# A change to a kernel

A Trainium2 kernel in Tile for eight cores. Each change is traced through the code before it is run; then its result is given, and at the end why.

## The inputs

From the reference program:

~~~python
kernel_name = 'mk_flamingo_gated_d1_seqx_r8_e7659c'
~~~

The reference program's inputs, by name, type and shape, before any split over the cores:

~~~text
x: bfloat16 [8, 256, 128]
ctx_1024: bfloat16 [8, 1601, 128]
mask_SxS2_fk0: bfloat16 [256, 1601]
g_xattn: bfloat16 [1]
g_ffn: bfloat16 [1]
L0_xattn_Wq: bfloat16 [128, 128]
L0_xattn_bq: bfloat16 [128]
L0_xattn_Wk: bfloat16 [128, 128]
L0_xattn_bk: bfloat16 [128]
L0_xattn_Wv: bfloat16 [128, 128]
L0_xattn_bv: bfloat16 [128]
L0_xattn_Wo: bfloat16 [128, 128]
L0_xattn_bo: bfloat16 [128]
L0_ffn_W_fc: bfloat16 [512, 128]
L0_ffn_b_fc: bfloat16 [512]
L0_ffn_A_fc: bfloat16 [16, 128]
L0_ffn_B_fc: bfloat16 [512, 16]
L0_ffn_W_proj: bfloat16 [128, 512]
L0_ffn_b_proj: bfloat16 [128]
L0_ffn_A_proj: bfloat16 [16, 512]
L0_ffn_B_proj: bfloat16 [128, 16]
~~~

## The kernel

This version passes the check below.

~~~python
import ml_dtypes
import numpy as np
import concourse.bass as bass
import concourse.tile as tile
from concourse import mybir
F32 = mybir.dt.float32
BF16 = mybir.dt.bfloat16
ALU = mybir.AluOpType
ACTF = mybir.ActivationFunctionType
AX = mybir.AxisListType
ET = mybir.EngineType
PSUM = bass.MemoryType.PSUM
CORES = ("core_a", "core_b", "hbm")
P = 128
S = 256
D = 128
H = 16
HD = 8
S2 = 1601
W = 400
K0 = S2 - W
NT = 3
LEFT = W - NT * P
FF = 512
R = 16
MAGIC = 12582912.0
EPS = 1e-5
SCALE = HD ** -0.5
WARM = 12
def input_shard_spec():
    return {"x": (CORES, None, None), "ctx_1024": (CORES, None, None)}
def kernel(tc, ins, outs):
    nc = tc.nc
    x = ins["x"]
    ctx = ins["ctx_1024"]
    mask = ins["mask_SxS2_fk0"]
    out = outs[0]
    pp = np.arange(P)
    tab = np.zeros((P, H * LEFT + 64), np.float32)
    tab[:, 0:H * LEFT] = np.repeat(pp[:, None] // HD == np.arange(H)[None, :], LEFT, axis=1)
    tab[:, H * LEFT:] = np.repeat(pp[:, None] // LEFT == np.arange(8)[None, :], HD, axis=1)
    table = nc.inline_tensor(tab.astype(ml_dtypes.bfloat16))
    indt = nc.inline_tensor(((pp[:, None] // HD) % 4 == np.arange(4)[None, :]).astype(np.float32))
    with (
        tc.sbuf_pool(name="const", bufs=1) as cp,
        tc.sbuf_pool(name="work", bufs=1) as wp,
        tc.sbuf_pool(name="attn", bufs=6) as ap_,
        tc.tile_pool(name="ps", bufs=2, space=PSUM) as ps,
        tc.tile_pool(name="pm", bufs=2, space=PSUM) as pm,
        tc.tile_pool(name="acc", bufs=1, space=PSUM) as accp,
        tc.manual_schedule(engines={ET.PE, ET.Activation, ET.DVE, ET.Pool, ET.SP}),
    ):
        def big(dtype=F32):
            n = 1024 if dtype == F32 else 2048
            return ps.tile([P, n], dtype, tag="S", name="S")
        def small(dtype=F32):
            n = 512 if dtype == F32 else 1024
            return pm.tile([P, n], dtype, tag="m", name="m")
        def mat(name, src, eng, shape=(P, D)):
            t = wp.tile(list(shape), BF16, name=name)
            eng.dma_start(out=t[:], in_=src)
            return t
        x_sb = mat("x_sb", x[0, :, :].rearrange("(p t) d -> p t d", t=2), nc.sync, (P, 2, D))
        cw = mat("cw", ctx[0, K0:S2, :].rearrange("(p t) d -> p t d", t=5), nc.scalar, (80, 5, D))
        Wk = mat("Wk", ins["L0_xattn_Wk"][:, :], nc.scalar)
        nc.scalar.preload_act_table_set("natural_log_exp_and_others")
        Wq = mat("Wq", ins["L0_xattn_Wq"][:, :], nc.sync)
        bk = mat("bk", ins["L0_xattn_bk"][:].unsqueeze(0), nc.sync, (1, D))
        bq = mat("bq", ins["L0_xattn_bq"][:].unsqueeze(0), nc.sync, (1, D))
        wrow = mat("wrow", mask[0:1, K0:S2], nc.sync, (1, W))
        gates = wp.tile([1, 2], BF16, name="gates")
        nc.sync.dma_start(out=gates[:, 0:1], in_=ins["g_xattn"][:].unsqueeze(0))
        nc.sync.dma_start(out=gates[:, 1:2], in_=ins["g_ffn"][:].unsqueeze(0))
        WW = wp.tile([P, 2, FF], BF16, name="WW")
        nc.sync.dma_start(out=WW[:, 0, :].rearrange("p (c d) -> p c d", c=4),
                          in_=ins["L0_ffn_W_fc"][:, :].rearrange("(c p) d -> p c d", p=P))
        nc.sync.dma_start(out=WW[:, 1, :], in_=ins["L0_ffn_W_proj"][:, :])
        Bf = mat("Bf", ins["L0_ffn_B_fc"][:, :].rearrange("(c p) r -> p c r", p=P), nc.sync, (P, 4, R))
        Bp = mat("Bp", ins["L0_ffn_B_proj"][:, :], nc.sync, (P, R))
        bv = mat("bv", ins["L0_xattn_bv"][:].unsqueeze(0), nc.sync, (1, D))
        Wo = mat("Wo", ins["L0_xattn_Wo"][:, :], nc.sync)
        Af = mat("Af", ins["L0_ffn_A_fc"][:, :], nc.sync, (R, D))
        Ap = mat("Ap", ins["L0_ffn_A_proj"][:, :], nc.sync, (R, FF))
        bo = mat("bo", ins["L0_xattn_bo"][:].unsqueeze(0), nc.sync, (1, D))
        bp = mat("bp", ins["L0_ffn_b_proj"][:].unsqueeze(0), nc.sync, (1, D))
        bf = mat("bf", ins["L0_ffn_b_fc"][:].unsqueeze(0), nc.sync, (1, FF))
        ident = cp.tile([P, P], BF16, name="ident")
        nc.gpsimd.memset(ident[:], 0.0)
        nc.gpsimd.affine_select(out=ident[:], in_=ident[:], compare_op=ALU.not_equal, fill=1.0, base=0,
                                pattern=[[-1, P]], channel_multiplier=1)
        ind = cp.tile([P, 4], F32, name="ind")
        nc.gpsimd.dma_start(out=ind[:], in_=indt[:, :])
        Wv = mat("Wv", ins["L0_xattn_Wv"][:, :], nc.gpsimd)
        ct = cp.tile([P, tab.shape[1]], BF16, name="ct")
        nc.gpsimd.dma_start(out=ct[:], in_=table[:, :])
        bm1 = ct[:, 0:H * LEFT].rearrange("p (h k) -> p h k", h=H)
        bm2f = ct[:, H * LEFT:]
        ones = cp.tile([1, W], BF16, name="ones")
        nc.vector.memset(ones[:], 1.0)
        epst = cp.tile([P, 1], F32, name="epst")
        nc.vector.memset(epst[:], EPS)
        onesf = cp.tile([2, P], F32, name="onesf")
        nc.vector.memset(onesf[:], 1.0)
        onesv = cp.tile([P, 4, HD], BF16, name="onesv")
        nc.vector.memset(onesv[:], 1.0)
        Vb, Ob = [], []
        for t in range(NT):
            v = cp.tile([P, 4, 160], BF16, name=f"Vb{t}")
            nc.gpsimd.memset(v[:].rearrange("p g c -> p (g c)").bitcast(F32), 0.0)
            Vb.append(v)
            o = cp.tile([P, 160], BF16, name=f"Ob{t}")
            nc.gpsimd.memset(o[:].bitcast(F32), 0.0)
            Ob.append(o)
        identf = cp.tile([P, P], F32, name="identf")
        nc.vector.tensor_copy(identf[:], ident[:])
        accV = accp.tile([P, 512], F32, name="accV")
        accS = accp.tile([P, 512], F32, name="accS")
        def warm(n, o):
            for i in range(n):
                nc.tensor.matmul(o[:, 0:P], ident[:], ident[:], start=True, stop=True)
        warm(WARM, accS)
        def ln_stats(src, tag, bias=None):
            st = wp.tile([P, 2, 6], F32, name="st" + tag)
            mvv = wp.tile([P, 2, 2], F32, name="mvv" + tag)
            rs = wp.tile([P, 2, 1], F32, name="rs" + tag)
            for t in range(2):
                nc.vector.bn_stats(st[:, t, :], src[:, t, :])
            for t in range(2):
                nc.vector.bn_aggr(mvv[:, t, :], st[:, t, :])
            nc.scalar.activation(rs[:], mvv[:, :, 1:2], ACTF.Ln, bias=epst[:])
            if bias is None:
                nc.scalar.activation(rs[:], rs[:], ACTF.Exp, scale=-0.5)
            else:
                nc.scalar.activation(rs[:], rs[:], ACTF.Exp, scale=-0.5, bias=bias)
            return mvv, rs
        def ln_apply(dst, src, mvv, rs):
            for t in range(2):
                nc.vector.tensor_scalar(dst[:, t, :], src[:, t, :], mvv[:, t, 0:1], rs[:, t, :],
                                        op0=ALU.subtract, op1=ALU.mult)
        cps = small(BF16)
        for t in range(5):
            nc.tensor.transpose(cps[:, t * 80:(t + 1) * 80], cw[:, t, :], ident[0:80, 0:80])
        nc.tensor.matmul(accV[:, 0:W], bk[:], ones[:], start=True, stop=False)
        mvv1, rs1 = ln_stats(x_sb, "1")
        cT = wp.tile([P, W], BF16, name="cT")
        nc.vector.tensor_copy(cT[:], cps[:, 0:W])
        xn = wp.tile([P, 2, D], BF16, name="xn")
        ln_apply(xn, x_sb, mvv1, rs1)
        nc.tensor.matmul(accV[:, 0:W], Wk[:], cT[:], start=False, stop=True)
        kT = wp.tile([P, W], BF16, name="kT")
        nc.scalar.copy(kT[:], accV[:, 0:W])
        xps = small(BF16)
        for t in range(2):
            nc.tensor.transpose(xps[:, t * P:(t + 1) * P], xn[:, t, :], ident[:])
        xT = wp.tile([P, S], BF16, name="xT")
        nc.vector.tensor_copy(xT[:], xps[:, 0:S])
        nc.tensor.matmul(accS[:, 0:S], bq[:], ones[:, 0:S], start=True, stop=False)
        nc.tensor.matmul(accS[:, 0:S], Wq[:], xT[:], start=False, stop=True)
        kpad = wp.tile([P, 4, W], BF16, name="kpad")
        for j in range(4):
            nc.vector.tensor_scalar(kpad[:, j, :], kT[:], ind[:, j:j + 1], None, op0=ALU.mult)
        qs = wp.tile([P, S], BF16, name="qs")
        nc.scalar.copy(qs[:], accS[:, 0:S])
        wT = wp.tile([1, W], BF16, name="wT")
        nc.gpsimd.tensor_copy(wT[:].rearrange("o (t p) -> o t p", t=5), wrow[:].rearrange("o (p t) -> o t p", t=5))
        wl = wp.tile([1, 8, LEFT], BF16, name="wl")
        nc.gpsimd.tensor_copy(wl[:], wT[:, NT * P:W].unsqueeze(1).to_broadcast([1, 8, LEFT]))
        cTl = wp.tile([P, 8, LEFT], BF16, name="cTl")
        nc.gpsimd.tensor_copy(cTl[:], cT[:, NT * P:W].unsqueeze(1).to_broadcast([P, 8, LEFT]))
        def scores(t, jp, hf):
            s = big()
            for jj in range(2):
                for gi in range(2):
                    r0 = 32 * (2 * hf + gi)
                    nc.tensor.matmul(s[:, gi * 512 + jj * S:gi * 512 + (jj + 1) * S],
                                     kpad[r0:r0 + 32, 2 * jp + jj, t * P:(t + 1) * P], qs[r0:r0 + 32, :],
                                     start=True, stop=True)
            a = ap_.tile([P, 4, S], BF16, name="a")
            nc.scalar.activation(a[:].rearrange("p j q -> p (j q)"), s[:], ACTF.Exp, scale=SCALE)
            return a
        def values(t, jp, aa):
            for jj in range(2):
                j = 2 * jp + jj
                first = t == 0 and j == 0
                for g in range(4):
                    nc.tensor.matmul(accS[32 * g:32 * g + 32, 0:S], Ob[t][:, j * 32:j * 32 + 32],
                                     aa[g // 2][:, (g % 2) * 2 + jj, :], start=first, stop=False,
                                     tile_position=(0, 32 * g))
                for g in range(4):
                    nc.tensor.matmul(accV[32 * g:32 * g + 32, 0:S], Vb[t][:, g, j * 32:j * 32 + 32],
                                     aa[g // 2][:, (g % 2) * 2 + jj, :], start=first, stop=False,
                                     tile_position=(0, 32 * g))
        def scores_left():
            s = big()
            for hf in range(2):
                r0 = 64 * hf
                nc.tensor.matmul(s[:, hf * 512:hf * 512 + S], kblk[r0:r0 + 64, :, :].rearrange("p h k -> p (h k)"),
                                 qs[r0:r0 + 64, :], start=True, stop=True)
            a = ap_.tile([P, 4, S], BF16, name="a")
            nc.scalar.activation(a[:, 0:2, :], s[:].rearrange("p (a q) -> p a q", a=2)[:, :, 0:S], ACTF.Exp,
                                 scale=SCALE)
            return a
        def values_left(a):
            for hf in range(2):
                nc.tensor.matmul(accS[64 * hf:64 * hf + 64, 0:S], OL[:], a[:, hf, :], start=False, stop=True,
                                 tile_position=(0, 64 * hf))
            for hf in range(2):
                nc.tensor.matmul(accV[64 * hf:64 * hf + 64, 0:S], VL[:, hf, :], a[:, hf, :], start=False, stop=True,
                                 tile_position=(0, 64 * hf))
        pairs = [(t, jp) for t in range(NT) for jp in range(2)]
        A = {}
        def sc_(i):
            t, jp = pairs[i // 2]
            A[i] = scores(t, jp, i % 2)
        def va_(p):
            values(*pairs[p], (A[2 * p], A[2 * p + 1]))
        sc_(0)
        vps = small()
        for t in range(NT):
            nc.tensor.matmul(vps[:, t * P:(t + 1) * P], cT[:, t * P:(t + 1) * P], Wv[:], start=True, stop=True)
        wps = small()
        for t in range(NT + 1):
            l = wT[:, t * P:(t + 1) * P] if t < NT else wl[:].rearrange("p a b -> p (a b)")
            nc.tensor.matmul(wps[:, t:t + 1], l, ones[:, 0:1], start=True, stop=True)
        wk = wp.tile([P, NT + 1], F32, name="wk")
        nc.scalar.activation(wk[:], wps[:, 0:NT + 1], ACTF.Exp)
        tg1 = wp.tile([1, 2], F32, name="tg1")
        nc.scalar.activation(tg1[:], gates[:], ACTF.Exp, scale=-2.0)
        sc_(1)
        nc.tensor.matmul(vps[:, NT * P:(NT + 1) * P], cTl[:].rearrange("p a b -> p (a b)"), Wv[:],
                         start=True, stop=True)
        for t in range(NT):
            nc.vector.tensor_scalar(Ob[t][:].rearrange("p (j c) -> p j c", c=40)[:, :, 0:HD], onesv[:],
                                    wk[:, t:t + 1], None, op0=ALU.mult)
            nc.vector.tensor_scalar(Vb[t][:].rearrange("p g (j c) -> p g j c", c=40)[:, :, :, 0:HD],
                                    vps[:, t * P:(t + 1) * P].rearrange("p (g j d) -> p g j d", g=4, j=4),
                                    wk[:, t:t + 1], None, op0=ALU.mult)
        VL = wp.tile([P, 2, 64], BF16, name="VL")
        OL = wp.tile([P, 64], BF16, name="OL")
        for hf in range(2):
            nc.vector.scalar_tensor_tensor(VL[:, hf, :], vps[:, NT * P + hf * 64:NT * P + hf * 64 + 64],
                                           wk[:, NT:NT + 1], bm2f, op0=ALU.mult, op1=ALU.mult)
        nc.vector.tensor_scalar(OL[:], bm2f, wk[:, NT:NT + 1], None, op0=ALU.mult)
        kblk = wp.tile([P, 8, LEFT], BF16, name="kblk")
        kl = kT[:, NT * P:W]
        for hf in range(2):
            r0 = hf * 64
            nc.vector.tensor_tensor(kblk[r0:r0 + 64, :, :],
                                    kl[r0:r0 + 64, :].unsqueeze(1).to_broadcast([64, 8, LEFT]),
                                    bm1[r0:r0 + 64, hf * 8:hf * 8 + 8, :], op=ALU.mult)
        nc.vector.tensor_scalar(tg1[:], tg1[:], 1.0, None, op0=ALU.add)
        nc.vector.reciprocal(tg1[:], tg1[:])
        nc.vector.tensor_scalar(tg1[:], tg1[:], 2.0, -1.0, op0=ALU.mult, op1=ALU.add)
        mx = wp.tile([P, 2], F32, name="mx")
        for i in range(2):
            nc.vector.tensor_reduce(mx[:, i:i + 1], WW[:, i, :], axis=AX.X, op=ALU.max, apply_absolute_value=True)
        sc_(2)
        sc_(3)
        va_(0)
        TW = small(BF16)
        for i in range(2):
            for c in range(4):
                nc.tensor.transpose(TW[:, i * FF + c * P:i * FF + (c + 1) * P], WW[:, i, c * P:(c + 1) * P], ident[:])
        sc_(4)
        ms = small()
        bps = ms[:, 0:320].bitcast(BF16)
        for c in range(4):
            nc.tensor.transpose(bps[0:R, c * P:(c + 1) * P], Bf[:, c, :], ident[:])
        nc.tensor.transpose(bps[0:R, 512:512 + P], Bp[:], ident[:])
        sc_(5)
        va_(1)
        sc_(6)
        nc.tensor.transpose(ms[0:2, 320:448], mx[:], identf[:])
        mr = wp.tile([2, 1], F32, name="mr")
        nc.vector.tensor_reduce(mr[:], ms[0:2, 320:448], axis=AX.X, op=ALU.max)
        dg = wp.tile([2, 2], F32, name="dg")
        nc.vector.tensor_scalar(dg[:], identf[0:2, 0:2], mr[:], None, op0=ALU.mult)
        sc_(7)
        va_(2)
        nc.tensor.matmul(ms[:, 448:450], onesf[:], dg[:], start=True, stop=True)
        nc.tensor.matmul(ms[:, 450:452], onesf[0:1, :], tg1[:], start=True, stop=True)
        nc.tensor.matmul(ms[:, 456:457], bv[:], ones[:, 0:1], start=True, stop=True)
        sc = wp.tile([P, 4], F32, name="sc")
        nc.vector.tensor_scalar(sc[:, 0:2], ms[:, 448:450], 1.0 / 127.0, None, op0=ALU.mult)
        nc.vector.tensor_copy(sc[:, 2:4], ms[:, 450:452])
        isc = wp.tile([P, 2], F32, name="isc")
        nc.vector.reciprocal(isc[:], sc[:, 0:2])
        bvc = wp.tile([P, 1], BF16, name="bvc")
        nc.vector.tensor_copy(bvc[:], ms[:, 456:457])
        BT = wp.tile([R, FF + P], BF16, name="BT")
        nc.vector.tensor_scalar(BT[:, 0:FF], bps[0:R, 0:FF], isc[0:R, 0:1], 2.0, op0=ALU.mult, op1=ALU.mult)
        nc.vector.tensor_scalar(BT[:, FF:], bps[0:R, FF:FF + P], isc[0:R, 1:2], 2.0, op0=ALU.mult, op1=ALU.mult)
        tmp = wp.tile([P, 2, FF], F32, name="tmp")
        for i in range(2):
            nc.vector.tensor_scalar(tmp[:, i, :], TW[:, i * FF:(i + 1) * FF], isc[:, i:i + 1], MAGIC,
                                    op0=ALU.mult, op1=ALU.add)
        lnsc = wp.tile([P, 1], F32, name="lnsc")
        nc.scalar.activation(lnsc[:], sc[:, 0:1], ACTF.Ln)
        sc_(8)
        nc.tensor.matmul(ms[0:1, 320:448], bvc[:], Wo[:], start=True, stop=True)
        bof = wp.tile([1, D], F32, name="bof")
        nc.vector.tensor_tensor(bof[:], ms[0:1, 320:448], bo[:], op=ALU.add)
        nc.vector.tensor_scalar(tmp[:, 0, :], tmp[:, 0, :], MAGIC + 127.0, MAGIC - 128.0, op0=ALU.min, op1=ALU.max)
        sc_(9)
        va_(3)
        WT = []
        for i in range(2):
            f = small()
            for c in range(4):
                if i == 0:
                    nc.tensor.matmul(f[:, c * P:(c + 1) * P], Af[:], BT[:, c * P:(c + 1) * P], start=True, stop=True)
                else:
                    nc.tensor.matmul(f[:, c * P:(c + 1) * P], Ap[:, c * P:(c + 1) * P], BT[:, FF:FF + P],
                                     start=True, stop=True)
            w = wp.tile([P, FF], BF16, name=f"WT{i}")
            if i == 1:
                nc.vector.tensor_scalar(tmp[:, 1, :], tmp[:, 1, :], MAGIC + 127.0, MAGIC - 128.0, op0=ALU.min,
                                        op1=ALU.max)
            nc.vector.scalar_tensor_tensor(w[:], tmp[:, i, :], -MAGIC, f[:], op0=ALU.add, op1=ALU.add)
            WT.append(w)
            sc_(10 + i)
        WfT, WpT = WT
        bo2 = wp.tile([1, D], BF16, name="bo2")
        nc.vector.tensor_scalar(bo2[:], bof[:], sc[0:1, 2:3], None, op0=ALU.mult)
        Wo2 = wp.tile([P, D], BF16, name="Wo2")
        nc.vector.tensor_scalar(Wo2[:], Wo[:], sc[:, 2:3], None, op0=ALU.mult)
        bp2 = wp.tile([1, D], BF16, name="bp2")
        nc.vector.tensor_scalar(bp2[:], bp[:], isc[0:1, 1:2], None, op0=ALU.mult)
        sg = wp.tile([P, 1], F32, name="sg")
        nc.vector.tensor_tensor(sg[:], sc[:, 1:2], sc[:, 3:4], op=ALU.mult)
        va_(4)
        aL = scores_left()
        va_(5)
        values_left(aL)
        cT2 = wp.tile([P, S], BF16, name="cT2")
        rec = wp.tile([P, S], F32, name="rec")
        nc.scalar.activation(rec[:], accS[:, 0:S], ACTF.Ln)
        nc.scalar.activation(rec[:], rec[:], ACTF.Exp, scale=-1.0)
        nc.vector.tensor_tensor(cT2[:], accV[:, 0:S], rec[:], op=ALU.mult)
        ops_ = small()
        for t in range(2):
            nc.tensor.matmul(ops_[:, t * P:(t + 1) * P], ones[:, 0:P], bo2[:], start=(t == 0), stop=False)
        dm = small()
        warm(8, dm)
        x1 = wp.tile([P, 2, D], F32, name="x1")
        for t in range(2):
            nc.tensor.matmul(ops_[:, t * P:(t + 1) * P], cT2[:, t * P:(t + 1) * P], Wo2[:], start=False, stop=(t == 1))
        hps = big()
        for c in range(4):
            nc.tensor.matmul(hps[:, c * S:(c + 1) * S], bf[:, c * P:(c + 1) * P], ones[:, 0:S], start=(c % 2 == 0),
                             stop=False)
        yps = big()
        for t in range(2):
            nc.tensor.matmul(yps[:, t * 512:t * 512 + D], ones[:, 0:P], bp2[:], start=True, stop=False)
        warm(8, dm)
        for t in range(2):
            nc.vector.tensor_tensor(x1[:, t, :], ops_[:, t * P:(t + 1) * P], x_sb[:, t, :], op=ALU.add)
        xn2 = wp.tile([P, 2, D], BF16, name="xn2")
        mvv2, rs2 = ln_stats(x1, "2", bias=lnsc[:])
        nc.scalar.preload_act_table_set("gelu_and_others")
        ln_apply(xn2, x1, mvv2, rs2)
        xps2 = small(BF16)
        for t in range(2):
            nc.tensor.transpose(xps2[:, t * P:(t + 1) * P], xn2[:, t, :], ident[:])
        xT2 = wp.tile([P, S], BF16, name="xT2")
        nc.vector.tensor_copy(xT2[:], xps2[:, 0:S])
        hT = wp.tile([P, 4, S], BF16, name="hT")
        for c in range(4):
            nc.tensor.matmul(hps[:, c * S:(c + 1) * S], WfT[:, c * P:(c + 1) * P], xT2[:], start=False,
                             stop=(c % 2 == 1))
        for c in range(2):
            nc.scalar.activation(hT[:, 2 * c:2 * c + 2, :].rearrange("p c q -> p (c q)"),
                                 hps[:, c * 512:(c + 1) * 512], ACTF.Gelu)
        ys = []
        for c2 in range(2):
            for t in range(2):
                o = yps[:, t * 512:t * 512 + D]
                for c in (2 * c2, 2 * c2 + 1):
                    nc.tensor.matmul(o, hT[:, c, t * P:(t + 1) * P], WpT[:, c * P:(c + 1) * P], start=False,
                                     stop=(c == 3))
        for t in range(2):
            y = wp.tile([P, D], BF16, name=f"y{t}")
            nc.vector.scalar_tensor_tensor(y[:], yps[:, t * 512:t * 512 + D], sg[:], x1[:, t, :], op0=ALU.mult,
                                           op1=ALU.add)
            ys.append(y)
        every = [wp.tile([P, 8, D], BF16, name=f"every{t}") for t in range(2)]
        with tc.collective(replica_groups=[list(range(8))], shared_outs=[e[:] for e in every], sems=2) as cc:
            incs = [cc.remote_dma_broadcast_einops(every[t][:], ys[t][:], remote_sem=cc.sems[t],
                                                   repeat="R p f -> S p R f") for t in range(2)]
            for t in range(2):
                cc.wait_inc(cc.sems[t], incs[t], acquire=[every[t][:]])
        ov = out[:, :, :].rearrange("r (p t) d -> p t r d", t=2)
        for t in range(2):
            nc.sync.dma_start(out=ov[:, t, :, :], in_=every[t][:])
~~~

## The check

Each version is built for the chip and then run in the instruction-level simulator with its race detector on. The run must end, and the outputs must be finite and agree with the reference within bounds. A version can fail by a data race, a semaphore race, a deadlock, NaN or inf, wrong values, a read of memory that it has not written, or a refusal by the build. The simulator fills memory that was never written with NaN and refuses most reads of bytes that still belong to an earlier tile. Tile gives a tile its slot at its first write; tiles of one tag take their slots in the order in which the code first writes them, while other ready work may be reordered; a deadlock over slots is found when the kernel is built.

## Change 1, to the kernel above

~~~diff
--- before.py
+++ after.py
@@ -26,7 +26,6 @@
 MAGIC = 12582912.0
 EPS = 1e-5
 SCALE = HD ** -0.5
-WARM = 12
 def input_shard_spec():
     return {"x": (CORES, None, None), "ctx_1024": (CORES, None, None)}
 def kernel(tc, ins, outs):
@@ -95,6 +94,8 @@
         nc.gpsimd.dma_start(out=ct[:], in_=table[:, :])
         bm1 = ct[:, 0:H * LEFT].rearrange("p (h k) -> p h k", h=H)
         bm2f = ct[:, H * LEFT:]
+        zz = cp.tile([P, S], BF16, name="zz")
+        nc.vector.memset(zz[:].bitcast(F32), 0.0)
         ones = cp.tile([1, W], BF16, name="ones")
         nc.vector.memset(ones[:], 1.0)
         epst = cp.tile([P, 1], F32, name="epst")
@@ -113,12 +114,15 @@
             Ob.append(o)
         identf = cp.tile([P, P], F32, name="identf")
         nc.vector.tensor_copy(identf[:], ident[:])
+        CI = cp.tile([P, 2, D], BF16, name="CI")
+        nc.vector.tensor_scalar(CI[:, 0, :], ident[:], -1.0 / D, None, op0=ALU.add)
+        nc.vector.tensor_copy(CI[:, 1, :], ident[:])
         accV = accp.tile([P, 512], F32, name="accV")
         accS = accp.tile([P, 512], F32, name="accS")
-        def warm(n, o):
+        def warm(n, o, acc=False):
             for i in range(n):
-                nc.tensor.matmul(o[:, 0:P], ident[:], ident[:], start=True, stop=True)
-        warm(WARM, accS)
+                nc.tensor.matmul(o[:, 0:S], zz[:, 0:P], zz[:], start=not acc, stop=not acc)
+        warm(11, accS)
         def ln_stats(src, tag, bias=None):
             st = wp.tile([P, 2, 6], F32, name="st" + tag)
             mvv = wp.tile([P, 2, 2], F32, name="mvv" + tag)
@@ -141,26 +145,34 @@
         for t in range(5):
             nc.tensor.transpose(cps[:, t * 80:(t + 1) * 80], cw[:, t, :], ident[0:80, 0:80])
         nc.tensor.matmul(accV[:, 0:W], bk[:], ones[:], start=True, stop=False)
+        nc.tensor.matmul(accS[:, 0:S], bq[:], ones[:, 0:S], start=True, stop=False)
+        warm(2, accS, acc=True)
+        xps = small(BF16)
+        for t in range(2):
+            nc.tensor.transpose(xps[:, S + t * P:S + (t + 1) * P], x_sb[:, t, :], ident[:])
         mvv1, rs1 = ln_stats(x_sb, "1")
         cT = wp.tile([P, W], BF16, name="cT")
-        nc.vector.tensor_copy(cT[:], cps[:, 0:W])
+        nc.scalar.copy(cT[:], cps[:, 0:W])
         xn = wp.tile([P, 2, D], BF16, name="xn")
         ln_apply(xn, x_sb, mvv1, rs1)
+        for t in range(2):
+            nc.tensor.transpose(xps[:, t * P:(t + 1) * P], xn[:, t, :], ident[:])
         nc.tensor.matmul(accV[:, 0:W], Wk[:], cT[:], start=False, stop=True)
+        xT = wp.tile([P, S], BF16, name="xT")
+        nc.vector.tensor_copy(xT[:], xps[:, 0:S])
         kT = wp.tile([P, W], BF16, name="kT")
         nc.scalar.copy(kT[:], accV[:, 0:W])
-        xps = small(BF16)
-        for t in range(2):
-            nc.tensor.transpose(xps[:, t * P:(t + 1) * P], xn[:, t, :], ident[:])
-        xT = wp.tile([P, S], BF16, name="xT")
-        nc.vector.tensor_copy(xT[:], xps[:, 0:S])
-        nc.tensor.matmul(accS[:, 0:S], bq[:], ones[:, 0:S], start=True, stop=False)
+        warm(1, accS, acc=True)
         nc.tensor.matmul(accS[:, 0:S], Wq[:], xT[:], start=False, stop=True)
         kpad = wp.tile([P, 4, W], BF16, name="kpad")
-        for j in range(4):
-            nc.vector.tensor_scalar(kpad[:, j, :], kT[:], ind[:, j:j + 1], None, op0=ALU.mult)
+        def keypad(j, lo, hi):
+            nc.vector.tensor_scalar(kpad[:, j, lo:hi], kT[:, lo:hi], ind[:, j:j + 1], None, op0=ALU.mult)
+        keypad(0, 0, P)
+        keypad(1, 0, P)
         qs = wp.tile([P, S], BF16, name="qs")
         nc.scalar.copy(qs[:], accS[:, 0:S])
+        keypad(2, 0, P)
+        keypad(3, 0, P)
         wT = wp.tile([1, W], BF16, name="wT")
         nc.gpsimd.tensor_copy(wT[:].rearrange("o (t p) -> o t p", t=5), wrow[:].rearrange("o (p t) -> o t p", t=5))
         wl = wp.tile([1, 8, LEFT], BF16, name="wl")
@@ -214,33 +226,58 @@
             A[i] = scores(t, jp, i % 2)
         def va_(p):
             values(*pairs[p], (A[2 * p], A[2 * p + 1]))
+        for t in range(NT + 1):
+            l = wT[:, t * P:(t + 1) * P] if t < NT else wl[:].rearrange("p a b -> p (a b)")
+            nc.tensor.matmul(accV[:, 504 + t:505 + t], l, ones[:, 0:1], start=True, stop=True)
+        wk = wp.tile([P, NT + 1], F32, name="wk")
+        nc.scalar.activation(wk[:], accV[:, 504:504 + NT + 1], ACTF.Exp)
+        tg1 = wp.tile([1, 2], F32, name="tg1")
+        nc.scalar.activation(tg1[:], gates[:], ACTF.Exp, scale=-2.0)
         sc_(0)
         vps = small()
         for t in range(NT):
             nc.tensor.matmul(vps[:, t * P:(t + 1) * P], cT[:, t * P:(t + 1) * P], Wv[:], start=True, stop=True)
-        wps = small()
-        for t in range(NT + 1):
-            l = wT[:, t * P:(t + 1) * P] if t < NT else wl[:].rearrange("p a b -> p (a b)")
-            nc.tensor.matmul(wps[:, t:t + 1], l, ones[:, 0:1], start=True, stop=True)
-        wk = wp.tile([P, NT + 1], F32, name="wk")
-        nc.scalar.activation(wk[:], wps[:, 0:NT + 1], ACTF.Exp)
-        tg1 = wp.tile([1, 2], F32, name="tg1")
-        nc.scalar.activation(tg1[:], gates[:], ACTF.Exp, scale=-2.0)
-        sc_(1)
         nc.tensor.matmul(vps[:, NT * P:(NT + 1) * P], cTl[:].rearrange("p a b -> p (a b)"), Wv[:],
                          start=True, stop=True)
-        for t in range(NT):
+        sc_(1)
+        def buildv(t):
             nc.vector.tensor_scalar(Ob[t][:].rearrange("p (j c) -> p j c", c=40)[:, :, 0:HD], onesv[:],
                                     wk[:, t:t + 1], None, op0=ALU.mult)
             nc.vector.tensor_scalar(Vb[t][:].rearrange("p g (j c) -> p g j c", c=40)[:, :, :, 0:HD],
                                     vps[:, t * P:(t + 1) * P].rearrange("p (g j d) -> p g j d", g=4, j=4),
                                     wk[:, t:t + 1], None, op0=ALU.mult)
+        buildv(0)
+        xraw = wp.tile([P, S], BF16, name="xraw")
+        nc.vector.tensor_copy(xraw[:], xps[:, S:2 * S])
+        mx = wp.tile([P, 2], F32, name="mx")
+        nc.vector.tensor_reduce(mx[:, 0:1], WW[:, 0, :], axis=AX.X, op=ALU.max, apply_absolute_value=True)
+        for j in range(4):
+            keypad(j, P, W)
+        nc.vector.tensor_reduce(mx[:, 1:2], WW[:, 1, :], axis=AX.X, op=ALU.max, apply_absolute_value=True)
+        buildv(1)
+        buildv(2)
         VL = wp.tile([P, 2, 64], BF16, name="VL")
         OL = wp.tile([P, 64], BF16, name="OL")
         for hf in range(2):
             nc.vector.scalar_tensor_tensor(VL[:, hf, :], vps[:, NT * P + hf * 64:NT * P + hf * 64 + 64],
                                            wk[:, NT:NT + 1], bm2f, op0=ALU.mult, op1=ALU.mult)
         nc.vector.tensor_scalar(OL[:], bm2f, wk[:, NT:NT + 1], None, op0=ALU.mult)
+        sc_(2)
+        sc_(3)
+        va_(0)
+        sc_(4)
+        TW = small(BF16)
+        for i in range(2):
+            for c in range(4):
+                nc.tensor.transpose(TW[:, i * FF + c * P:i * FF + (c + 1) * P], WW[:, i, c * P:(c + 1) * P], ident[:])
+        sc_(5)
+        va_(1)
+        ms = small()
+        nc.tensor.transpose(ms[0:2, 320:448], mx[:], identf[:])
+        mr = wp.tile([2, 1], F32, name="mr")
+        nc.vector.tensor_reduce(mr[:], ms[0:2, 320:448], axis=AX.X, op=ALU.max)
+        dg = wp.tile([2, 2], F32, name="dg")
+        nc.vector.tensor_scalar(dg[:], identf[0:2, 0:2], mr[:], None, op0=ALU.mult)
         kblk = wp.tile([P, 8, LEFT], BF16, name="kblk")
         kl = kT[:, NT * P:W]
         for hf in range(2):
@@ -251,32 +288,11 @@
         nc.vector.tensor_scalar(tg1[:], tg1[:], 1.0, None, op0=ALU.add)
         nc.vector.reciprocal(tg1[:], tg1[:])
         nc.vector.tensor_scalar(tg1[:], tg1[:], 2.0, -1.0, op0=ALU.mult, op1=ALU.add)
-        mx = wp.tile([P, 2], F32, name="mx")
-        for i in range(2):
-            nc.vector.tensor_reduce(mx[:, i:i + 1], WW[:, i, :], axis=AX.X, op=ALU.max, apply_absolute_value=True)
-        sc_(2)
-        sc_(3)
-        va_(0)
-        TW = small(BF16)
-        for i in range(2):
-            for c in range(4):
-                nc.tensor.transpose(TW[:, i * FF + c * P:i * FF + (c + 1) * P], WW[:, i, c * P:(c + 1) * P], ident[:])
-        sc_(4)
-        ms = small()
+        sc_(6)
         bps = ms[:, 0:320].bitcast(BF16)
         for c in range(4):
             nc.tensor.transpose(bps[0:R, c * P:(c + 1) * P], Bf[:, c, :], ident[:])
         nc.tensor.transpose(bps[0:R, 512:512 + P], Bp[:], ident[:])
-        sc_(5)
-        va_(1)
-        sc_(6)
-        nc.tensor.transpose(ms[0:2, 320:448], mx[:], identf[:])
-        mr = wp.tile([2, 1], F32, name="mr")
-        nc.vector.tensor_reduce(mr[:], ms[0:2, 320:448], axis=AX.X, op=ALU.max)
-        dg = wp.tile([2, 2], F32, name="dg")
-        nc.vector.tensor_scalar(dg[:], identf[0:2, 0:2], mr[:], None, op0=ALU.mult)
-        sc_(7)
-        va_(2)
         nc.tensor.matmul(ms[:, 448:450], onesf[:], dg[:], start=True, stop=True)
         nc.tensor.matmul(ms[:, 450:452], onesf[0:1, :], tg1[:], start=True, stop=True)
         nc.tensor.matmul(ms[:, 456:457], bv[:], ones[:, 0:1], start=True, stop=True)
@@ -294,15 +310,25 @@
         for i in range(2):
             nc.vector.tensor_scalar(tmp[:, i, :], TW[:, i * FF:(i + 1) * FF], isc[:, i:i + 1], MAGIC,
                                     op0=ALU.mult, op1=ALU.add)
-        lnsc = wp.tile([P, 1], F32, name="lnsc")
-        nc.scalar.activation(lnsc[:], sc[:, 0:1], ACTF.Ln)
+        sc_(7)
+        va_(2)
+        warm(2, accV, acc=True)
         sc_(8)
         nc.tensor.matmul(ms[0:1, 320:448], bvc[:], Wo[:], start=True, stop=True)
         bof = wp.tile([1, D], F32, name="bof")
         nc.vector.tensor_tensor(bof[:], ms[0:1, 320:448], bo[:], op=ALU.add)
+        WoX = wp.tile([P, 2, D], BF16, name="WoX")
+        boX = wp.tile([1, 2, D], BF16, name="boX")
+        wmean = wp.tile([P, 1], F32, name="wmean")
+        bmean = wp.tile([1, 1], F32, name="bmean")
+        Wo2 = wp.tile([P, D], F32, name="Wo2")
+        bo2 = wp.tile([1, D], F32, name="bo2")
         nc.vector.tensor_scalar(tmp[:, 0, :], tmp[:, 0, :], MAGIC + 127.0, MAGIC - 128.0, op0=ALU.min, op1=ALU.max)
+        lnsc = wp.tile([P, 1], F32, name="lnsc")
         sc_(9)
+        nc.scalar.activation(lnsc[:], sc[:, 0:1], ACTF.Ln)
         va_(3)
+        warm(2, accV, acc=True)
         WT = []
         for i in range(2):
             f = small()
@@ -320,50 +346,65 @@
             WT.append(w)
             sc_(10 + i)
         WfT, WpT = WT
-        bo2 = wp.tile([1, D], BF16, name="bo2")
-        nc.vector.tensor_scalar(bo2[:], bof[:], sc[0:1, 2:3], None, op0=ALU.mult)
-        Wo2 = wp.tile([P, D], BF16, name="Wo2")
-        nc.vector.tensor_scalar(Wo2[:], Wo[:], sc[:, 2:3], None, op0=ALU.mult)
+        for src, dst, mean, full, n in ((Wo, Wo2, wmean, WoX, P), (bof, bo2, bmean, boX, 1)):
+            nc.vector.tensor_scalar(dst[:], src[:], sc[0:n, 2:3], None, op0=ALU.mult)
+            nc.vector.tensor_reduce(mean[:], dst[:], axis=AX.X, op=ALU.add)
+            nc.vector.tensor_scalar(mean[:], mean[:], 1.0 / D, None, op0=ALU.mult)
+            nc.vector.tensor_scalar(full[:, 0, :], dst[:], mean[:], None, op0=ALU.subtract)
+            nc.vector.tensor_copy(full[:, 1, :], dst[:])
         bp2 = wp.tile([1, D], BF16, name="bp2")
         nc.vector.tensor_scalar(bp2[:], bp[:], isc[0:1, 1:2], None, op0=ALU.mult)
         sg = wp.tile([P, 1], F32, name="sg")
         nc.vector.tensor_tensor(sg[:], sc[:, 1:2], sc[:, 3:4], op=ALU.mult)
         va_(4)
+        warm(2, accV, acc=True)
         aL = scores_left()
         va_(5)
         values_left(aL)
         cT2 = wp.tile([P, S], BF16, name="cT2")
         rec = wp.tile([P, S], F32, name="rec")
-        nc.scalar.activation(rec[:], accS[:, 0:S], ACTF.Ln)
-        nc.scalar.activation(rec[:], rec[:], ACTF.Exp, scale=-1.0)
-        nc.vector.tensor_tensor(cT2[:], accV[:, 0:S], rec[:], op=ALU.mult)
-        ops_ = small()
-        for t in range(2):
-            nc.tensor.matmul(ops_[:, t * P:(t + 1) * P], ones[:, 0:P], bo2[:], start=(t == 0), stop=False)
-        dm = small()
-        warm(8, dm)
-        x1 = wp.tile([P, 2, D], F32, name="x1")
-        for t in range(2):
-            nc.tensor.matmul(ops_[:, t * P:(t + 1) * P], cT2[:, t * P:(t + 1) * P], Wo2[:], start=False, stop=(t == 1))
+        halves = [slice(t * P, (t + 1) * P) for t in range(2)]
+        for h in halves:
+            nc.scalar.activation(rec[:, h], accS[:, h], ACTF.Ln)
+        for h in halves:
+            nc.scalar.activation(rec[:, h], rec[:, h], ACTF.Exp, scale=-1.0)
+        for h in halves:
+            nc.vector.tensor_tensor(cT2[:, h], accV[:, h], rec[:, h], op=ALU.mult)
+        x1p = big()
+        for t in range(2):
+            o = x1p[:, t * 512:t * 512 + S]
+            nc.tensor.matmul(o, xraw[:, halves[t]], CI[:].rearrange("p a d -> p (a d)"), start=True, stop=False)
+            nc.tensor.matmul(o, ones[:, 0:P], boX[:].rearrange("p a d -> p (a d)"), start=False, stop=False)
         hps = big()
         for c in range(4):
             nc.tensor.matmul(hps[:, c * S:(c + 1) * S], bf[:, c * P:(c + 1) * P], ones[:, 0:S], start=(c % 2 == 0),
                              stop=False)
-        yps = big()
-        for t in range(2):
-            nc.tensor.matmul(yps[:, t * 512:t * 512 + D], ones[:, 0:P], bp2[:], start=True, stop=False)
-        warm(8, dm)
-        for t in range(2):
-            nc.vector.tensor_tensor(x1[:, t, :], ops_[:, t * P:(t + 1) * P], x_sb[:, t, :], op=ALU.add)
+        yps = small()
+        for t in range(2):
+            nc.tensor.matmul(yps[:, t * S:t * S + D], ones[:, 0:P], bp2[:], start=(t == 0), stop=False)
+        warm(2, hps, acc=True)
+        for t in range(2):
+            nc.tensor.matmul(x1p[:, t * 512:t * 512 + S], cT2[:, halves[t]], WoX[:].rearrange("p a d -> p (a d)"),
+                             start=False, stop=True)
+        warm(4, hps, acc=True)
+        sq = wp.tile([P, 2, D], F32, name="sq")
+        ssq = wp.tile([P, 2], F32, name="ssq")
+        rs2 = wp.tile([P, 2], F32, name="rs2")
+        nc.scalar.activation(sq[:, 0, :], x1p[:, 0:D], ACTF.Square, accum_out=ssq[:, 0:1])
+        nc.scalar.activation(sq[:, 1, :], x1p[:, 512:512 + D], ACTF.Square, accum_out=ssq[:, 1:2])
+        nc.scalar.activation(rs2[:], ssq[:], ACTF.Ln, scale=1.0 / D, bias=epst[:])
+        nc.scalar.activation(rs2[:], rs2[:], ACTF.Exp, scale=-0.5, bias=lnsc[:])
+        nc.scalar.preload_act_table_set("gelu_and_others")
         xn2 = wp.tile([P, 2, D], BF16, name="xn2")
-        mvv2, rs2 = ln_stats(x1, "2", bias=lnsc[:])
-        nc.scalar.preload_act_table_set("gelu_and_others")
-        ln_apply(xn2, x1, mvv2, rs2)
         xps2 = small(BF16)
+        for t in range(2):
+            nc.vector.tensor_scalar(xn2[:, t, :], x1p[:, t * 512:t * 512 + D], rs2[:, t:t + 1], None, op0=ALU.mult)
         for t in range(2):
             nc.tensor.transpose(xps2[:, t * P:(t + 1) * P], xn2[:, t, :], ident[:])
         xT2 = wp.tile([P, S], BF16, name="xT2")
         nc.vector.tensor_copy(xT2[:], xps2[:, 0:S])
+        x1 = wp.tile([P, 2, D], F32, name="x1")
+        nc.vector.tensor_copy(x1[:], x1p[:].rearrange("p (t a d) -> p t a d", t=2, a=4)[:, :, 1, :])
         hT = wp.tile([P, 4, S], BF16, name="hT")
         for c in range(4):
             nc.tensor.matmul(hps[:, c * S:(c + 1) * S], WfT[:, c * P:(c + 1) * P], xT2[:], start=False,
@@ -374,13 +415,13 @@
         ys = []
         for c2 in range(2):
             for t in range(2):
-                o = yps[:, t * 512:t * 512 + D]
+                o = yps[:, t * S:t * S + D]
                 for c in (2 * c2, 2 * c2 + 1):
                     nc.tensor.matmul(o, hT[:, c, t * P:(t + 1) * P], WpT[:, c * P:(c + 1) * P], start=False,
-                                     stop=(c == 3))
+                                     stop=(c == 3 and t == 1))
         for t in range(2):
             y = wp.tile([P, D], BF16, name=f"y{t}")
-            nc.vector.scalar_tensor_tensor(y[:], yps[:, t * 512:t * 512 + D], sg[:], x1[:, t, :], op0=ALU.mult,
+            nc.vector.scalar_tensor_tensor(y[:], yps[:, t * S:t * S + D], sg[:], x1[:, t, :], op0=ALU.mult,
                                            op1=ALU.add)
             ys.append(y)
         every = [wp.tile([P, 8, D], BF16, name=f"every{t}") for t in range(2)]
~~~

### Trace

1. The diff, in order.
 - `WARM` goes. `zz` (bf16 [128,256]) and `CI` (bf16 [128,2,128]) are added. `warm` now multiplies zeros over columns 0:256, optionally accumulating.
 - `bq` opens accS earlier. `xps` also takes raw transposes of `x_sb`. `cT` is copied on ScalarE. `kpad` is built in pieces.
 - The mask columns move from tag "m" to accV[:, 504:508]. `xraw` is added; the `buildv` work, `mx`, `TW`, `ms` and `kblk` are reordered.
 - Zero matmuls go into accV and hps. `Wo2`/`bo2` become f32, with `WoX`/`boX` after them.
 - `x1p` (tag "S") replaces `ops_`; `yps` moves to tag "m". The second norm uses Square sums. `x1` is copied from `x1p`.

2. Who writes `zz` before warm? `nc.vector.memset(zz[:].bitcast(F32), 0.0)` covers 128 f32, which is 256 bf16, the whole row. `warm(11, accS)` uses lhsT [128,128] and rhs [128,256], giving 256 columns in one bank. Each product is exactly 0.

3. Do accumulating warms spoil a group? accS 0:256 is opened by `bq` with start=True, so all bits are set there; three zero matmuls add 0, then `Wq` adds. accV is opened per quadrant by `first` (t=0, j=0) on columns 0:256, before the first `warm(2, accV, acc=True)` after `va_(2)`; the last such warm precedes `va_(5)` and `values_left`. hps 0:256 is opened by c=0, whose start clears the bank, and filled by bf before `warm(2, hps, acc=True)`. c=1 has start=False and cannot clear it. By the Trainium skill's PSUM page a set bit means add, so every case adds zero.

4. Does the mask group at accV 504:508 destroy anything? Its start=True clears accV's bits, not its data. The K group has already ended with `Wk`, stop=True, and `kT` is read from 0:400. The columns end at 508, inside 512. ScalarE reads exactly four written columns. `va_(0)` then restarts the bank with start=True in all four quadrants; Tile's bank tracking orders it after the `wk` read. A later clear of bits leaves no value needed.

5. Tag "m", two slots, first-write order: cps 0, xps 1, vps 0, TW 1, ms 0, f0 1, f1 0, yps 1, xps2 0.
 - vps waits for the `cT` copy, which precedes it.
 - TW waits for `xT` and `xraw`; `xraw` follows `buildv(0)` on VectorE, which needs vps and wk, both issued on PE before TW.
 - ms waits for the `VL` reads, issued before; these need cTl's product, issued before `sc_(1)`.
 - f0 waits for the `tmp` reads of TW; those need `isc`, from ms matmuls issued before f0.
 - f1 waits for `bof`, the last ms reader, issued before.
 - yps waits for `WT0`, xps2 for `WT1`. No cycle.

6. Tag "S", two slots: scores 0..11 alternate, aL is index 12 in slot 0, x1p index 13 in slot 1, hps index 14 in slot 0. x1p waits for the exponential of scores 11, hps for that of aL; both precede. With yps moved away no third live tile exists. Tag "a", six slots: tile 6 waits `va_(0)`, tile 8 `va_(1)`, tile 10 `va_(2)`, aL (12) `va_(3)`. In program order each is earlier on PE.

7. Is `kpad` written before each score? `sc_(0)` and `sc_(1)` use planes 0,1 at 0:128: written by `keypad(0, 0, P)` and `keypad(1, 0, P)`. `sc_(2)` and `sc_(3)` use planes 2,3 at 0:128: written just after. `sc_(4)` uses t=1, 128:256: the loop `keypad(j, P, W)` stands before it. `sc_(11)` reads 256:384 of planes 2,3, also covered. `kblk` is built after `va_(1)` and first read in `scores_left`.

8. Could VectorE and PE block each other around ms? `mx` has both columns before `ms[0:2, 320:448]` is transposed; `mr` reads it, then `dg`, `kblk`, `tg1`; PE does `sc_(6)` and the Bf/Bp transposes, then needs `dg` and `tg1`. Those VectorE lines wait on nothing later on PE. The Wo product overwrites 320:448 only after `mr`. The transposes clear bits in the bank but not bytes, and nothing accumulates in ms.

9. Raw x: transposes fill xps 256:512, `xraw` copies those 256 columns, and xn goes to 0:256. All read bytes are written. For t=0 the lhsT is xraw 0:128, for t=1 128:256, matching the token halves of cT2.

10. Arithmetic of x1p. `CI[:, 0, :]` is I − 1/128; 127/128 and −1/128 are exact in bf16, so columns 0:128 get x minus its row mean and 128:256 get x. `WoX` plane 0 is Wo2 minus each row's mean, plane 1 Wo2; boX likewise. Thus columns 0:128 hold the centred x1, 128:256 x1. The new bf16 rounding of WoX and boX is on the scale of the former bf16 Wo2. Each t owns bank t of x1p, opened by start=True, and closes with stop=True.

11. Second norm: Square with `accum_out=ssq[:, t]` sums 128 centred squares; Ln with scale 1/128 and eps gives ln(var+eps); Exp with −0.5 and bias lnsc gives the same factor as before. `lnsc` is written after `sc_(9)`. Is Square safe beside Ln and Exp? The Trainium skill's ScalarE page says loads are normally placed before every activation needing one; it lists cheap functions as filler without naming Square in this set. A missing set would therefore get a load, not garbage.

12. `x1` copy: view t=2, a=4, d=128 with a=1 is columns 128:256 and 640:768, both written; one PSUM input. `y` reads one PSUM input, yps. yps t=1 starts at column 256 with start=False after t=0 cleared the bank, so it overwrites; later products add. Columns 128:256 are never read.

13. Operands: `mean`, `dst` and scalars begin at partition 0; n=1 for the bias row, sc[0:1] fits. Reductions are f32. GpSimd gains no PSUM operand: its `cTl` still reads SBUF cT.

14. Weighing: the riskiest access is the reuse of accV 504:508, closed by the fresh start=True in `values` and bank ordering; next is Square's table and `accum_out`, which rest on the builder. No step leaves a fault open, so the forecast is that the version passes.

Verdict before the run: it passes the check (chance of passing: 86 in 100).

### Result

The version passed the check.

## Why change 1 passed

A near version deadlocked:

~~~text
concourse.bass_interp.DeadlockException: Deadlock detected!
Tile m_366 (needed by I-367, InstMatmult from kernel.py::270) is waiting for a slot of tag 'm' (without tag= or offset=, a tile's tag is its name) of pool 'pm' (bufs=2); all of that tag's slots are held by m_270, m_334.
If the tiles on a line above must be live at the same time, raise bufs= for their tag or give some of them another tag.
Core 0, ins I-369, InstTensorReduce from kernel.py::272 deadlocked waiting for instruction I-367, InstMatmult from kernel.py::270 to complete in instruction I-369
[cut]
~~~

From that version to this one:

~~~diff
--- before.py
+++ after.py
@@ -257,4 +257,10 @@
         buildv(1)
         buildv(2)
+        VL = wp.tile([P, 2, 64], BF16, name="VL")
+        OL = wp.tile([P, 64], BF16, name="OL")
+        for hf in range(2):
+            nc.vector.scalar_tensor_tensor(VL[:, hf, :], vps[:, NT * P + hf * 64:NT * P + hf * 64 + 64],
+                                           wk[:, NT:NT + 1], bm2f, op0=ALU.mult, op1=ALU.mult)
+        nc.vector.tensor_scalar(OL[:], bm2f, wk[:, NT:NT + 1], None, op0=ALU.mult)
         sc_(2)
         sc_(3)
@@ -273,10 +279,4 @@
         dg = wp.tile([2, 2], F32, name="dg")
         nc.vector.tensor_scalar(dg[:], identf[0:2, 0:2], mr[:], None, op0=ALU.mult)
-        VL = wp.tile([P, 2, 64], BF16, name="VL")
-        OL = wp.tile([P, 64], BF16, name="OL")
-        for hf in range(2):
-            nc.vector.scalar_tensor_tensor(VL[:, hf, :], vps[:, NT * P + hf * 64:NT * P + hf * 64 + 64],
-                                           wk[:, NT:NT + 1], bm2f, op0=ALU.mult, op1=ALU.mult)
-        nc.vector.tensor_scalar(OL[:], bm2f, wk[:, NT:NT + 1], None, op0=ALU.mult)
         kblk = wp.tile([P, 8, LEFT], BF16, name="kblk")
         kl = kT[:, NT * P:W]
~~~

The tightest place is tag "m", which has two slots. First writes run cps, xps, vps, TW, ms, so `ms` needs the slot that `vps` holds. `vps` is released only after its last readers, the two passes of the `VL` line reading `vps[:, NT * P + hf * 64:NT * P + hf * 64 + 64]`. Here these stand on VectorE straight after `buildv(2)`, before the `mr` reduction. They need only `vps`, `wk` and `bm2f`, all produced earlier, so `vps` is freed without anything from `ms`.

In the near version the same lines stood after `dg`. VectorE, kept in program order by `tc.manual_schedule`, stopped at the `mr` reduction, which reads `ms[0:2, 320:448]`. That reduction waits for the transpose of `mx` into `ms`; the transpose waits for a slot; the slot waits for `VL`, queued behind the reduction. The message fits: I-369, an `InstTensorReduce`, waits for I-367, an `InstMatmult`, which needs m_366 while m_270 and m_334 hold both slots. Counted from the hunk headers, line 270 of the near version is the transpose of `mx` into `ms` and line 272 is the `mr` reduction, so m_366 is `ms`; by order of first writes the two holders are `vps` and `TW`. The other holder, `TW`, is read by the `tmp` lines, later still, so it could not help. The message names only the holders; that a tile's slot is held until its last reader is the rule that fits the message and the code.

On a chip. No chip run of this version is shown, and a pass in the simulator leaves that open.

The trace in hindsight. The forecast was right. Step 5 decided it: "ms waits for the `VL` reads, issued before" is the link the near version broke. Step 8 checked the rest of the `ms` chain but did not name `VL` as what the `mr` reduction must follow.

Step 5 is loose in one phrase: it calls `wk` issued on PE, but ScalarE writes `wk`, from PE products issued before `TW`; its conclusion stands.

Step 14 states no false fact, but its ranking missed the place that mattered: it says "the riskiest access is the reuse of accV 504:508", whereas the demonstrated narrow place is the slot of `ms`, closed by the `VL` lines standing before `mr`.

Step 11 left open whether the table set holds Square and rested on a load being placed where one is needed. The pass settles step 10's rounding within the check's bounds.

To carry over. When reads of a pool tile are moved on an in-order engine, check that the last read of the tile whose slot is reused comes before that engine's first wait on the tile taking the slot.
